# A change to a kernel

A Trainium2 kernel in raw Bass. Each change is traced through the code before it is run; then its result is given, and at the end why.

## The inputs

The reference program's inputs, by name, type and shape:

~~~text
x: float32 [1250, 512]
src: int32 [40000]
dst: int32 [40000]
edge_type_4: int32 [40000]
L0_gnn_self_W: float32 [512, 512]
L0_gnn_self_b: float32 [512]
L0_gnn_rel_W: float32 [4, 512, 512]
L0_gnn_rel_b: float32 [4, 512]
L0_gnn_ln1_w: float32 [512]
L0_gnn_ln1_b: float32 [512]
L0_gnn_W1: float32 [512, 1024]
L0_gnn_b1: float32 [1024]
L0_gnn_W2: float32 [1024, 512]
L0_gnn_b2: float32 [512]
L0_gnn_ln2_w: float32 [512]
L0_gnn_ln2_b: float32 [512]
L0_mix_Wq: float32 [512, 512]
L0_mix_bq: float32 [512]
L0_mix_Wk: float32 [512, 512]
L0_mix_bk: float32 [512]
L0_mix_Wv: float32 [512, 512]
L0_mix_bv: float32 [512]
L0_mix_Wp: float32 [512, 512]
L0_mix_bp: float32 [512]
L0_ffn_w_gate: float32 [1408, 512]
L0_ffn_w_up: float32 [1408, 512]
L0_ffn_w_down: float32 [512, 1408]
~~~

## The kernel

This version passes the check below. Parts that the changes do not touch are left out, as marked.

~~~python
from contextlib import ExitStack
import numpy as np
import concourse.bass as bass
from concourse import mybir
F32, F32R, F16, I32 = mybir.dt.float32, mybir.dt.float32r, mybir.dt.float16, mybir.dt.int32
ALU, ACT, AX = mybir.AluOpType, mybir.ActivationFunctionType, mybir.AxisListType
EPS = 1e-5
N, D, E, R, HEADS = 1250, 512, 40000, 4, 8
P = 128
T, NT = 10, 125
C = D // P
DH = D // HEADS
FF1, FFN = 2 * D, 1408
K1, KF = FF1 // P, FFN // P
GROUPS_PER_TILE, GW = 4, 32
# ... lines 16 to 18 left out
ROUND, HALF = 10, 5
# ... lines 20 to 24 left out
def program(nc, a, out):
# ... lines 26 to 28 left out
    with top:
        def sem(name):
            return top.enter_context(nc.semaphore(name))
        def tensors(stack):
            return lambda name, shape, dt=F32: stack.enter_context(nc.sbuf_tensor(name, shape, dt))
        bank = [top.enter_context(nc.psum_tensor(f"bank{i}", [P, 512], F32)) for i in range(8)]
        sb = tensors(top)
# ... lines 36 to 38 left out
        st = ExitStack()
        sb = tensors(st)
        ctxbd = sb("ctxbd", [P, 4, P])
        ksumbd = sb("ksumbd", [P, 4, P])
        st.close()
        sb = tensors(top)
# ... lines 45 to 52 left out
        st = ExitStack()
        sb = tensors(st)
        wrawA = [sb(f"wrawA{s}", [P, K1 * P]) for s in range(2)]
        tmpA = [sb(f"tmpA{s}", [P, CHW]) for s in range(2)]
        at = sb("at", [P, CHW])
# ... lines 58 to 64 stand in the diff
        qs = sb("qs", [P, 5, KF])
        low = ExitStack()
        sb = tensors(low)
        xn = sb("xn", [NT, T, D])
        qT = sb("qT", [P, C, N])
        st = ExitStack()
        sb = tensors(st)
        wstage = sb("wstage", [P, 3, C, D])
        ei = sb("ei", [P, 3, EB, P], I32)
# ... lines 74 to 77 left out
        gbi = sb("gbi", [P, G + 1], I32)
        tni = sb("tni", [P, EB], I32)
        tn = sb("tn", [P, EB])
        tnr = sb("tnr", [P, EB])
        ga = sb("ga", [P, G + 1])
        gv = sb("gv", [P, EB, 2, G + 1])
# ... lines 84 to 107 stand in the diff
        idx = sb("idx", [P, 2, HALF], I32)
        gb = sb("gb", [P, G + 1])
        bounds = sb("bounds", [1, 2 * (G + 1)], I32)
# ... lines 111 to 117 stand in the diff
        zero16 = sb("zero16", [P, D], F16)
        one16 = sb("one16", [P, 2], F16)
        ones = sb("ones", [P, 2])
# ... lines 121 to 124 left out
        rdeg = sb("rdeg", [NT, 1])
        st6 = sb("st6", [NT, 6])
        mv = sb("mv", [NT, 2])
        sd = sb("sd", [NT, 1])
        rs = sb("rs", [NT, 1])
        st.close()
        st = ExitStack()
        sb = tensors(st)
# ... lines 133 to 135 left out
        sb = tensors(up)
# ... lines 137 to 142 left out
        sb = tensors(st)
# ... lines 144 to 146 left out
        st = ExitStack()
        sb = tensors(st)
# ... lines 149 to 151 left out
        sb = tensors(up)
# ... lines 153 to 163 left out
        sb = tensors(st)
        whD, wlD = [sb("whD0", [P, KF * P], F32R)], [sb("wlD0", [P, KF * P], F32R)]
        outTD = sb("outTD", [P, N])
        whD.append(sb("whD1", [P, KF * P], F32R))
        wlD.append(sb("wlD1", [P, KF * P], F32R))
        wrawD = [wrawD0, sb("wrawD1", [P, KF * P])]
        wqD = [wqD0, sb("wqD1", [P, KF * P])]
        st.close()
# ... lines 172 to 175 left out
        def S(name):
            if name not in s:
                s[name] = sem(name)
            return s[name]
# ... lines 180 to 186 stand in the diff
            var_ready=1, sd_ready=1, x1_ready=1, soft_step=6, tail_step=7)
        def cur(name, i, k=1):
            return PER_TILE[name] * (i + 1) + k
        def prev(name, i):
            return PER_TILE[name] * (i + 1)
        def start_credit(eng, names):
            for n in names:
                eng.sem_inc(S(n), PER_TILE[n])
        def transposes(dst_bank, src_of, n, rows, cols, width):
            for c in range(n):
                last = nc.tensor.transpose(dst_bank[0:cols, c * width:c * width + rows], src_of(c), ident[0:rows, 0:rows])
            return last
        def bview(b, n, w):
            return b[:, 0:n * w].rearrange("p (c w) -> p c w", c=n)
        TS, QK, SPS, AGG, CTX = bank[1], (bank[2], bank[3]), bank[4], bank[5], (bank[6], bank[7])
        TP = bank[0]
        SUMT = (TS, bank[3], TS, TS)
        CNT = bank[0][:, 504:505]
        DEG = bank[0][0:NT, 506:508]
        MARK = bank[0][:, 508:509]
        CREDIT = 4
        PASS_COUNTS = dict(loaded=0) | {k: CREDIT for k in ("whi", "wlo", "mm", "wT", "quant", "outT", "backT", "backed", "used")}
        class Pass:
# ... lines 210 to 226 left out
            def cur(self, what, u, k=None):
                m = self.per[what]
                return u * m + (self.base[what] + (m if k is None else k))
            def prev(self, what, u):
                return u * self.per[what] + self.base[what]
# ... lines 232 to 241 left out
        TB = (bank[6], bank[7])
        XB = bank[3:6]
        MB = ((bank[0], bank[1], bank[2]), (bank[3], bank[4], bank[5]))
# ... lines 245 to 249 left out
        def f32(v):
            return v.bitcast(F32)
# ... lines 252 to 262 left out
        def _(sp):
            xv = x.rearrange("(t p) f -> p t f", p=NT)
            for h in range(2):
                ts = slice(h * T // 2, (h + 1) * T // 2)
                sp.dma_start(xn[0:112, ts, :], xv[0:112, ts, :]).then_inc(S(f"x_loaded{h}"), 16)
                sp.dma_start(xn[112:NT, ts, :], xv[112:NT, ts, :]).then_inc(S(f"x_loaded{h}"), 16)
            sp.wait_ge(S("epad"), 1)
            full = (EB - 1) * P
            rest = E // P - full
            for n, v in enumerate((src, dst, typ)):
                sp.dma_start(ei[:, n, 0:EB - 1, :], v[0:full * P].rearrange("(b t e) -> t b e", t=P, e=P)).then_inc(S("edges_loaded"), 16)
                sp.dma_start(ei[0:rest, n, EB - 1, :], v[full * P:(full + rest) * P].rearrange("(t e) -> t e", e=P)).then_inc(S("edges_loaded"), 16)
                sp.dma_start(ei[rest:rest + 1, n, EB - 1, 0:E % P], v[(full + rest) * P:E].rearrange("(t e) -> t e", t=1)).then_inc(S("edges_loaded"), 16)
            for n, m in enumerate(("q", "k", "v")):
                sp.dma_start(wstage[:, n, :, :], a["L0_mix_W" + m].rearrange("(b p) f -> p b f", p=P)).then_inc(S(f"w{m}_loaded"), 16)
            for n, v in (("bq", "L0_mix_bq"), ("bk", "L0_mix_bk"), ("bv", "L0_mix_bv"),
                         ("self_b", "L0_gnn_self_b"), ("ln1_w", "L0_gnn_ln1_w"), ("ln1_b", "L0_gnn_ln1_b")):
                sp.dma_start(bcast[n][:, :], a[v].rearrange("(o f) -> o f", o=1).broadcast_to([NT, D])).then_inc(S("biases_loaded"), 16)
            for r in range(R):
                sp.dma_start(relb[r * GW:(r + 1) * GW, :], a["L0_gnn_rel_b"][r:r + 1, :].broadcast_to([GW, D])).then_inc(S("biases_loaded"), 16)
            sp.dma_start(selfW[:, :, :], a["L0_gnn_self_W"].rearrange("(c p) f -> p c f", p=P)).then_inc(S("selfW_loaded"), 16)
            sp.dma_start(b1c[:, :], a["L0_gnn_b1"].rearrange("(c p) -> p c", p=P), allow_slow_non_contiguous=True).then_inc(S("biases_loaded"), 16)
            for h in range(2):
                ts = slice(h * T // 2, (h + 1) * T // 2)
                sp.wait_ge(S("xlo_ready"), (h + 1) * T // 2)
                sp.wait_ge(S("xhi_ready"), (h + 1) * T // 2)
                sp.dma_start(xg.rearrange("(t p) f -> p t f", p=NT)[:, ts, :], xgst[:, ts, :]).then_inc(xg_stored[h], 16)
            sp.wait_ge(S("wT_ps"), 3 * C)
            sp.wait_ge(S("bound_int"), 1)
            sp.wait_ge(S("edge_out"), 2)
            sp.wait_ge(S("consts_vec"), N_CONSTS)
            for k in range(2):
                sp.wait_ge(xg_stored[k], 16)
            for r in range(R):
                sp.wait_ge(S("group_done"), cur("group_done", 0, r + 1))
                sp.dma_start(relW[:, r * C:(r + 1) * C, :], a["L0_gnn_rel_W"][r].rearrange("(c p) f -> p c f", p=P)).then_inc(S("relW_loaded"), 16)
            def load(p, u, sl):
                sp.wait_ge(p.s(p.raw_free, sl), p.prev(p.raw_free, u))
# ... lines 301 to 303 left out
                sp.dma_start(dst_ap, p.src(u, sl)).then_inc(p.s("loaded", sl), 16)
            def load_pass(p):
                with sp.Fori(0, p.U) as u:
                    for sl in range(2):
# ... lines 308 to 313 stand in the diff
            sp.wait_ge(S("pair_ready"), W1.U)
            for sl in range(2):
                load(WP, 0, sl)
            for sl in range(2):
                sp.wait_ge(W2.s("wlo", sl), W2.cur("wlo", W2.U - 1))
            sp.dma_start(yx[0:112, :, :], xv[0:112, :, :]).then_inc(S("x_again"), 16)
            sp.dma_start(yx[112:NT, :, :], xv[112:NT, :, :]).then_inc(S("x_again"), 16)
            for sl in range(2):
                sp.wait_ge(W2.s("mm", sl), W2.cur("mm", W2.U - 1))
            for n in bcast2:
                sp.dma_start(bcast2[n][:, :], row("L0_mix_bp" if n == "bp" else "L0_gnn_" + n)).then_inc(S("bias2_loaded"), 16)
# ... lines 325 to 328 left out
            for sl in range(2):
                sp.wait_ge(GU.s("mm", sl), GU.cur("mm", GU.U - 1))
# ... lines 331 to 335 left out
            for o in range(2 * WD.U):
                sp.wait_ge(WD.s("backed", o % 2), WD.cur("backed", o // 2))
                sp.dma_start(ov[0:112, :, o * P:(o + 1) * P], yx[0:112, :, o * P:(o + 1) * P]).then_inc(S("out_stored"), 16)
                sp.dma_start(ov[112:NT, :, o * P:(o + 1) * P], yx[112:NT, :, o * P:(o + 1) * P]).then_inc(S("out_stored"), 16)
            sp.wait_ge(S("out_stored"), 16 * 4 * WD.U)
        @block.gpsimd
        def _(pool):
# ... lines 343 to 349 left out
            nc.gpsimd.iota(gbi[:, 0:G], pattern=[[NT, T], [GW, 4]], base=0, channel_multiplier=0).then_inc(S("consts_iota"), 1)
            nc.gpsimd.memset(gbi[:, G:G + 1], N).then_inc(S("consts_iota"), 1)
            nc.gpsimd.iota(tni[:, :], pattern=[[P, EB]], base=0, channel_multiplier=1).then_inc(S("consts_iota"), 1)
            nc.gpsimd.iota(ikey[:, :], pattern=[[KEY, R], [1, GW]], base=0, channel_multiplier=0).then_inc(S("consts_iota"), 1)
            nc.gpsimd.iota(gmi[:, :, :], pattern=[[-1, 4], [0, GW]], base=0, channel_multiplier=1).then_inc(S("consts_iota"), 1)
# ... lines 355 to 377 left out
            with pool.Fori(0, W1.U) as u:
                for sl in range(2):
                    for ch, (n0, n1) in enumerate(CH):
                        g = (bass.ds(2 * u + sl, 1), slice(n0, n1))
                        pool.wait_ge(S("phi"), 6 * u + (3 * sl + ch + 1))
                        G_.tensor_tensor(gl[:, g[0], g[1]].rearrange("p o n -> p (o n)"), tmpA[(3 * sl + ch) % 2][:, 0:n1 - n0],
                                         f32(gh[:, g[0], g[1]]).rearrange("p o n -> p (o n)"), ALU.subtract).then_inc(S("plo"), 1)
            pool.wait_ge(S("b2_loaded"), 16)
            pool.wait_ge(S("x1c_ps"), T)
            for t in range(T):
                G_.tensor_tensor(xn[:, t, :], xn[:, t, :], b2[:, :], ALU.add).then_inc(S("b2_added"), 1)
            for pr in range(C):
                pool.wait_ge(S("attn_hi"), pr + 1)
                G_.tensor_tensor(x1l[:, pr, :], qT[:, pr, :], f32(x1h[:, pr, :]), ALU.subtract).then_inc(S("attn_lo"), 1)
            pool.wait_ge(S("bias2_loaded"), 48)
            G_.tensor_tensor(bcast2["bp"][:, :], bcast2["bp"][:, :], bcast2["ln2_b"][:, :], ALU.add).then_inc(S("bias_sum"), 1)
            pool.wait_ge(S("bias_sum"), 1)
            def quantised(p, u, sl):
                pool.wait_ge(S("quant_step"), quant_at(p, u, sl, QSTEPS))
                w, wq = p.raw[sl][:, 0:p.K * P], p.q[sl][:, 0:p.K * P]
                G_.tensor_tensor(wq, wq, w, ALU.add).then_inc(p.s("quant", sl), 1)
            for t in range(T):
                pool.wait_ge(S("ln2_scaled"), t + 1)
                G_.tensor_tensor(xn[:, t, :], xn[:, t, :], bcast2["bp"][:, :], ALU.add).then_inc(S("ln2_ready"), 1)
            quantised(GU, 0, 0)
            quantised(GU, 0, 1)
            def gateup(u, last):
# ... lines 405 to 409 left out
                for ch, (n0, n1) in enumerate(CH):
                    pool.wait_ge(S("sil"), 3 * u + (ch + 1))
                    G_.tensor_tensor(hl[:, bass.ds(u, 1), n0:n1].rearrange("p o n -> p (o n)"), sg[ch][:, 0:n1 - n0],
                                     f32(hh[:, bass.ds(u, 1), n0:n1]).rearrange("p o n -> p (o n)"), ALU.subtract).then_inc(S("plo"), 1)
# ... lines 414 to 421 left out
        def _(act):
            start_credit(act, ["xs_ready", "xT_ready", "q_exp", "k_exp", "qT_saved", "S_saved", "ST_saved", "sd_ready"])
            pass_credit(act, ["whi", "outT", "used"])
            act.wait_ge(S("ln0_stats"), T + 1)
# ... lines 426 to 440 stand in the diff
                act.wait_ge(S("var_ready"), cur("var_ready", i))
                nc.scalar.activation(sd[:, :], mv[:, 1:2], ACT.Sqrt, bias=epsc[0:NT, 0:1]).then_inc(S("sd_ready"), 1)
            def tile(i, first):
                def save_S(j):
                    act.wait_ge(S("group_done"), cur("group_done", i, j + 1))
                    if j == 0:
                        act.wait_ge(S("cnt_ready"), prev("cnt_ready", i))
                    nc.scalar.copy(cntb[:, j:j + 1], CNT).then_inc(S("S_saved"), 1)
                    nc.scalar.activation(S_sb[:, j % 2, :], SPS[:, :], ACT.Copy, scale=1.0 / XSCALE).then_inc(S("S_saved"), 1)
                def save_ST(j):
                    act.wait_ge(S("ST_ps"), cur("ST_ps", i, j + 1))
                    nc.scalar.copy(ST[:, :, :, GW * j:GW * (j + 1)],
                                   SUMT[j][:, :].rearrange("p (c t d) -> p c t d", c=C, t=R)).then_inc(S("ST_saved"), 1)
                save_S(0)
# ... lines 455 to 461 stand in the diff
                save_ST(1)
                if not first:
                    tail_sd(i - 1)
                save_S(2)
                act.wait_ge(S("q_shift"), cur("q_shift", i))
                nc.scalar.activation(qf[:, :], qf[:, :], ACT.Exp).then_inc(S("q_exp"), 1)
                act.wait_ge(S("k_shift"), cur("k_shift", i))
# ... lines 469 to 472 left out
                nc.scalar.copy(qT[:, :, bass.ds(i * NT, NT)], bview(TP, C, NT)).then_inc(S("qT_saved"), 1)
# ... lines 474 to 480 left out
            act.wait_ge(S("x1_ready"), cur("x1_ready", T - 1))
            act.wait_ge(S("ctx_bd_ready"), 1)
            act.wait_ge(S("rel_done"), cur("rel_done", T - 1))
            def weights_hi(p, u, sl):
                for ci, (k0, k1) in enumerate(p.chunks):
# ... lines 486 to 491 left out
                    if ci == 0:
                        act.wait_ge(p.s("mm", sl), p.prev("mm", u))
                    nc.scalar.copy(p.h[sl][:, k0 * P:k1 * P], source).then_inc(p.s("whi", sl), 1)
# ... lines 495 to 546 left out
            def attention_hi(u, sl):
# ... lines 548 to 551 left out
                nc.scalar.copy(x1h[:, 2 * u + sl, :], qT[:, 2 * u + sl, :]).then_inc(S("attn_hi"), 1)
# ... lines 553 to 558 left out
            def beside_chain(p, u, sl):
                if p is WP and (u, sl) == (0, 0):
                    act.wait_ge(S("ln2_rs"), 1)
                    for t in range(T):
                        nc.scalar.activation(xn[:, t, :], xn[:, t, :], ACT.Copy, scale=lnrs[:, t:t + 1]).then_inc(S("ln2_scaled"), 1)
            pair_operands(0)
            weights_hi(W1, 0, 0)
            for t in range(T):
                act.wait_ge(S("x1c_ps"), t + 1)
                nc.scalar.copy(x1h[:, :, t * NT:(t + 1) * NT], bview(XB[t % 3], C, NT)).then_inc(S("x1c_hi"), 1)
# ... lines 569 to 573 left out
            for t in range(T):
                act.wait_ge(S("n3c_ps"), t + 1)
                nc.scalar.copy(nh[:, :, t * NT:(t + 1) * NT], bview(XB[t % 3], C, NT)).then_inc(S("n3c_hi"), 1)
# ... lines 577 to 579 left out
        def _(pe):
            pe.sem_inc(S("attn_ps"), 3)
            start_credit(pe, ["xnT_ps", "q_ps", "k_ps", "v_ps", "self_ps", "qT_ps", "ctx_done", "group_done", "ST_ps", "rel_done"])
            pe.sem_inc(S("slots_used"), ROUND)
            pass_credit(pe, ["mm", "wT", "backT"])
            pe.wait_ge(S("consts_iota"), 1)
            def weights_T(n):
                pe.wait_ge(S(f"w{'qkv'[n]}_loaded"), 16)
                for c in range(C):
# ... lines 589 to 597 stand in the diff
            pe.wait_ge(S("bound_val"), N_BOUND)
            W2G = 2 * (G + 1)
# ... lines 600 to 605 stand in the diff
            for b in CTX:
# ... lines 607 to 612 stand in the diff
                for r in range(r0, r1):
                    for c in range(C):
                        nc.tensor.matmul(AGG[0:NT, :], ST[:, c, r, 0:NT], relW[:, r * C + c, :], start=r + c == 0, stop=False)
            def relation_biases(i):
                pe.wait_ge(S("A_ready"), cur("A_ready", i))
                av = A[:, :, :].rearrange("p g d -> p (g d)")[:, 0:NT]
                nc.tensor.matmul(AGG[0:NT, :], av, relb[:, :], start=False, stop=True)
                nc.tensor.matmul(DEG, av, ones[:, :], start=True, stop=True, skip_group_check=True).then_inc(S("rel_done"), 1)
            def tile(i, first):
                def neighbours(j):
                    lo = pe.value_load(bounds[0:1, bass.ds(i * 4 + j, 1)], min_val=0, max_val=ETILES)
                    hi = pe.value_load(bounds[0:1, bass.ds(i * 4 + (j + G + 1), 1)], min_val=0, max_val=ETILES)
                    pe.wait_ge(S("S_saved"), 2 * (i * 4 + j) + 8)
                    nc.tensor.matmul(SPS[:, :], zero16[:, 0:P], zero16[:, :], start=True, stop=False, skip_group_check=True)
# ... lines 627 to 633 stand in the diff
                    with pe.Fori(lo, hi, ROUND) as tb:
                        m = pe.snap(n, min_val=0, max_val=G * 33)
                        for h in range(2):
                            pe.wait_ge(S("oh_ready"), m * 2 + (h + 3))
                            for k in range(HALF):
                                slot = HALF * h + k
                                pe.wait_ge(gathered[slot], m * 16 + 16)
                                nc.tensor.matmul(SPS[:, :], oh[:, h, k, :], ring[:, slot, 0:D], start=False, stop=False, skip_group_check=True)
                                nc.tensor.matmul(SPS[:, :], oh[:, h, k, :], ring[:, slot, D:2 * D], start=False, stop=False, skip_group_check=True)
                                nc.tensor.matmul(CNT, oh[:, h, k, :], one16[:, 0:1], start=False, stop=False,
                                                 skip_group_check=True).then_inc(S("slots_used"), 1)
                        pe.reg_add(n, n, 1)
                    nc.tensor.matmul(MARK, zero16[:, 0:P], zero16[:, 0:1], start=False, stop=True,
                                     skip_group_check=True).then_inc(S("group_done"), 1)
# ... lines 648 to 657 stand in the diff
                neighbours(1)
                pe.wait_ge(S("S_saved"), 2 * (i * 4 + 1) + 10)
                pe.wait_ge(S("xs_ready"), cur("xs_ready", i))
# ... lines 661 to 687 stand in the diff
                    last = nc.tensor.matmul(CTX[pr // 2][:, 130 * (pr % 2):130 * (pr % 2) + 130], kf[:, pr * P:(pr + 1) * P], vf[:, pr, :],
                                            start=False, stop=True, skip_group_check=True)
                last.then_inc(S("ctx_done"), 1)
# ... lines 691 to 696 left out
            with pe.Fori(1, T) as i:
                pe.wait_ge(S("ST_saved"), prev("ST_saved", i))
# ... lines 699 to 702 left out
            def to_columns(name, ready, ch):
                t0 = 0 if ch == 0 else -(-CH[ch - 1][1] // NT)
                t1_ = -(-CH[ch][1] // NT)
                for t in range(t0, t1_):
# ... lines 707 to 710 left out
                    transposes(XB[t % 3], lambda c: xn[:, t, c * P:(c + 1) * P], C, NT, P, NT).then_inc(S(name + "_ps"), 1)
                for part in ("_hi", "_lo"):
                    pe.wait_ge(S(name + part), t1_)
            def weights_T2(p, u, sl, part, before=None):
# ... lines 715 to 719 left out
                for ci, (k0, k1) in list(enumerate(p.chunks))[2 * part:2 * part + 2]:
# ... lines 721 to 733 left out
                    last = transposes(TB[b % 2], lambda c: w[sl][:, (k0 + c) * P:(k0 + c + 1) * P], k1 - k0, P, P, P)
# ... lines 735 to 745 left out
            def products(p, u, sl, before=nothing, amid=nothing, after=nothing):
                for ch, (n0, n1) in enumerate(CH):
# ... lines 748 to 755 left out
                    for kc in range(p.K):
                        ws = slice(kc * P, (kc + 1) * P)
                        for wgt, mov in ((p.h, p.act[0]), (p.h, p.act[1]), (p.l, p.act[0])):
                            last = nc.tensor.matmul(MB[sl][ch][:, 0:w], wgt[sl][:, ws], mov[:, kc, n0:n1],
# ... lines 760 to 767 left out
            def back(p, u, sl, part, weights):
# ... lines 769 to 780 left out
                for q, (t0, t1_) in list(enumerate(BACK))[2 * part:2 * part + 2]:
                    for t in range(t0, t1_):
                        last = nc.tensor.transpose(TB[q % 2][0:NT, (t - t0) * P:(t - t0 + 1) * P],
# ... lines 784 to 817 left out
            def x1_tile_ready(t):
                pe.wait_ge(S("x1_ready"), cur("x1_ready", t))
                if t == 2:
                    pe.wait_ge(S("y_ready"), cur("y_ready", T - 1))
# ... lines 822 to 834 left out
            pe.wait_ge(S("v_biased"), cur("v_biased", T - 1))
# ... lines 836 to 839 left out
            run(GU, (WD, 0, 0), before_gu)
            chain(DOWN, {WD: before_wd})
# ... lines 842 to 848 stand in the diff
            dve.sem_inc(S("attn_full"), 1)
            dve.sem_inc(S("quant_step"), QSTEPS)
# ... lines 851 to 864 left out
            const(V.tensor_copy(gmask[:, :, :], gmi[:, :, :]))
            dve.wait_ge(S("consts_vec"), 7)
            for q in range(4):
                quad = gmask[GW * q:GW * (q + 1), :, :]
                last = V.tensor_scalar(quad, quad, float(GW * q), None, ALU.is_equal)
            const(last)
# ... lines 871 to 877 stand in the diff
                V.bn_stats(lnst[:, t, :], xn[:, t, :]).then_inc(S("ln0_stats"), 1)
            dve.wait_ge(S("ln0_stats"), T)
            for t in range(T):
                last = V.bn_aggr(lnmv[:, t, :], lnst[:, t, :])
            last.then_inc(S("ln0_stats"), 1)
            dve.wait_ge(S("edges_loaded"), 16 * 9)
            V.scalar_tensor_tensor(ekey[:, :, :], ei[:, 2, :, :], float(KEY), ei[:, 1, :, :], ALU.mult, ALU.add).then_inc(S("edge_prep"), 1)
# ... lines 885 to 894 left out
            bound(V.tensor_scalar(emin[:, :], emin[:, :], 1.0 - GW, None, ALU.add), False)
            bound(V.tensor_scalar(tnr[:, :], tn[:, :], -1.0, 400.0, ALU.mult, ALU.add))
            for b in range(EB):
                bound(V.tensor_scalar(ga[:, :], gb[:, :], emin[:, b:b + 1], None, ALU.is_ge))
                bound(V.scalar_tensor_tensor(ga[:, :], gb[:, :], emax[:, b:b + 1], ga[:, :], ALU.is_le, ALU.mult))
                bound(V.tensor_scalar(gv[:, b, 0, :], ga[:, :], tnr[:, b:b + 1], None, ALU.mult), False)
                bound(V.scalar_tensor_tensor(gv[:, b, 1, :], ga[:, :], tn[:, b:b + 1], ga[:, :], ALU.mult, ALU.add))
# ... lines 902 to 905 left out
            for t in range(T):
                V.tensor_scalar(xn[:, t, :], xn[:, t, :], lnmv[:, t, 0:1], lnrs[:, t:t + 1], ALU.subtract, ALU.mult).then_inc(S("xn_rows"), 1)
            dve.wait_ge(S("edge_T"), 1)
            V.tensor_copy(keyT[:, :], bank[4][:, 0:EB * P]).then_inc(S("edge_out"), 1)
            V.tensor_copy(srcT[:, :], bank[5][:, 0:EB * P]).then_inc(S("edge_out"), 1)
            dve.wait_ge(S("bound_T"), 1)
            V.reduce_max(gm[:, :], bank[6][0:2 * (G + 1), 0:EB * P], AX.X).then_inc(S("bound_max"), 1)
            dve.wait_ge(S("bound_T"), 2)
            V.tensor_scalar(gr[:, :], bank[7][0:1, 0:2 * (G + 1)], -1.0, 400.0, ALU.mult, ALU.add).then_inc(S("bound_row"), 1)
            dve.wait_ge(S("bound_row"), 1)
            V.tensor_scalar(bounds[:, 0:G + 1], gr[:, 0:G + 1], float(ETILES - 1), None, ALU.min)
            V.tensor_copy(bounds[:, G + 1:], bank[7][0:1, G + 1:2 * (G + 1)]).then_inc(S("bound_int"), 1)
            for t in range(T):
# ... lines 919 to 924 stand in the diff
                lo = dve.value_load(bounds[0:1, bass.ds(g, 1)], min_val=0, max_val=ETILES)
                hi = dve.value_load(bounds[0:1, bass.ds(g + (G + 1), 1)], min_val=0, max_val=ETILES)
                m = dve.snap(n, min_val=0, max_val=G * 33)
                dve.wait_ge(S("oh_ready"), m * 2 + 2)
                V.tensor_scalar(iotaG[:, :], iotaK[:, :], gb[:, bass.ds(g, 1)], None, ALU.add).then_inc(S("iotaG_ready"), 1)
                with dve.Fori(lo, hi, ROUND) as tb:
                    m = dve.snap(n, min_val=0, max_val=G * 33)
                    for h in range(2):
                        dve.wait_ge(S("slots_used"), m * ROUND + HALF * (h + 1))
                        dve.wait_ge(S("iotaG_ready"), g + 1)
                        V.tensor_tensor(oh[:, h, :, :], iotaG[:, :].rearrange("p (o c) -> p o c", o=1).broadcast_to([P, HALF, P]),
                                        keyT[:, bass.ds(tb + HALF * h, HALF)].rearrange("p (k o) -> p k o", o=1).broadcast_to([P, HALF, P]),
                                        ALU.is_equal).then_inc(S("oh_ready"), 1)
                    dve.reg_add(n, n, 1)
            dve.wait_ge(S("edge_out"), 2)
            dve.wait_ge(S("bound_int"), 1)
            for k in range(2):
# ... lines 942 to 947 stand in the diff
            def over(v):
                return v[:, :].rearrange("p (h o) -> p h o", o=1).broadcast_to([NT, HEADS, DH])
            def tail(i):
                dve.wait_ge(S("rel_done"), cur("rel_done", i))
                V.tensor_scalar(rdeg[:, :], DEG[:, 0:1], 1.0, None, ALU.max).then_inc(S("tail_step"), 1)
# ... lines 953 to 972 stand in the diff
                    dve.wait_ge(S(name + "_ps"), cur(name + "_ps", i))
                    V.tensor_tensor(z[:, :], b[0:NT, :], bcast["b" + name][:, :], ALU.add).then_inc(S(name + "_biased"), 1)
# ... lines 975 to 977 left out
                    V.tensor_tensor(heads(z), heads(z), over(mx), ALU.subtract).then_inc(S(name + "_shift"), 1)
                def normed(name, z, sm, k):
# ... lines 980 to 984 left out
                    V.tensor_tensor(heads(z), heads(z), over(sm), ALU.mult).then_inc(S(name + "_soft"), 1)
                onehots(i * 4 + 1)
# ... lines 987 to 992 stand in the diff
                dve.wait_ge(S("ctx_done"), prev("ctx_done", i))
                shifted(QK[1], "k", kf, mxk, 2)
                normed("q", qf, smq, 3)
                normed("k", kf, smk, 5)
                onehots(i * 4 + 4)
                dve.wait_ge(S("v_ps"), cur("v_ps", i))
# ... lines 999 to 1004 stand in the diff
                dve.wait_ge(S("S_saved"), cur("S_saved", i, 8))
                V.transpose(cntT[:, :], cntb[:, :]).then_inc(S("cnt_ready"), 1)
                dve.wait_ge(S("cnt_ready"), cur("cnt_ready", i))
                V.tensor_tensor(A[:, :, :], gmask[:, :, :], cntT[:, :].rearrange("p (o d) -> p o d", o=1).broadcast_to([P, 4, GW]),
                                ALU.mult).then_inc(S("A_ready"), 1)
# ... lines 1010 to 1014 left out
            for pr in range(4):
                o = 130 * (pr % 2)
                V.tensor_tensor(ctxbd[:, pr, :], CTX[pr // 2][:, o:o + P], bmask[:, :], ALU.mult)
                last = V.tensor_scalar(ksumbd[:, pr, :], bmask[:, :], CTX[pr // 2][:, o + P:o + P + 1], None, ALU.mult)
            last.then_inc(S("ctx_bd_ready"), 1)
            def columns_lo(name, hi, lo, t):
                dve.wait_ge(S(name + "_hi"), t + 1)
                nodes = slice(t * NT, (t + 1) * NT)
                V.tensor_tensor(lo[:, :, nodes], bview(XB[t % 3], C, NT), f32(hi[:, :, nodes]), ALU.subtract).then_inc(S(name + "_lo"), 1)
            def weights_lo(p, u, sl):
                for ci, (k0, k1) in enumerate(p.chunks):
                    dve.wait_ge(p.s("whi", sl), p.cur("whi", u, ci + 1))
                    source = TB[tb_of(p, sl, ci)][:, 0:(k1 - k0) * P] if p.transposed else p.raw[sl][:, 0:p.K * P]
                    V.tensor_tensor(p.l[sl][:, k0 * P:k1 * P], source, f32(p.h[sl][:, k0 * P:k1 * P]), ALU.subtract).then_inc(p.s("wlo", sl), 1)
            def quantise(p, u, sl):
# ... lines 1030 to 1034 left out
                if not (isinstance(u, int) and u == 0):
                    dve.wait_ge(p.s("wT", sl), p.prev("wT", u))
# ... lines 1037 to 1040 left out
                V.tensor_scalar(qs[:, 1, 0:K], qs[:, 0, 0:K], 1.0 / P, EPS, ALU.mult, ALU.add).then_inc(step, 1)
                dve.wait_ge(step, at_step(2))
                for n, m in enumerate((0.5, -0.5, -1.0)):
                    V.tensor_scalar(qs[:, 2 + n, 0:K], qs[:, 1, 0:K], m, None, ALU.mult).then_inc(step, 1)
                dve.wait_ge(step, at_step(5))
                for k, g in groups:
                    last = V.tensor_scalar(wq[:, g], w[:, g], qs[:, 2, k:k + 1], None, ALU.is_gt)
                last.then_inc(step, 1)
                dve.wait_ge(step, at_step(6))
                for k, g in groups:
                    last = V.scalar_tensor_tensor(wq[:, g], w[:, g], qs[:, 3, k:k + 1], wq[:, g], ALU.is_lt, ALU.subtract)
                last.then_inc(step, 1)
                dve.wait_ge(step, at_step(7))
                for k, g in groups:
                    last = V.scalar_tensor_tensor(wq[:, g], wq[:, g], qs[:, 4, k:k + 1], w[:, g], ALU.mult, ALU.subtract)
# ... lines 1056 to 1196 left out
~~~

## The check

Each version is built for the chip and then run in the instruction-level simulator with its race detector on. The run must end, and the outputs must be finite and agree with the reference within bounds. A version can fail by a data race, a semaphore race, a deadlock, NaN or inf, wrong values, a read of memory that it has not written, or a refusal by the build. The simulator fills memory that was never written with NaN and refuses most reads of bytes that still belong to an earlier tile.

## Change 1, to the kernel above

~~~diff
--- before.py
+++ after.py
@@ -58,7 +58,9 @@
         b2 = sb("b2", [NT, D])
         st.close()
         st = ExitStack()
-        xgst = tensors(st)("xgst", [NT, T, 2 * D], F16)
+        sb = tensors(st)
+        wqkvl = [sb(f"wqkvl{c}", [P, 3, D], F32R) for c in range(C - 1)]
+        xs = sb("xs", [NT, D])
         st.close()
         sb = tensors(top)
         yx = sb("yx", [NT, T, D])
@@ -84,24 +86,27 @@
         gm = sb("gm", [2 * (G + 1), 1])
         gr = sb("gr", [1, 2 * (G + 1)])
         ikey = sb("ikey", [P, P], I32)
+        gmi = sb("gmi", [P, 4, GW], I32)
+        xgst = sb("xgst", [NT, T, 2 * D], F16)
         st.close()
         st = ExitStack()
         sb = tensors(st)
         ST = sb("ST", [P, C, R, P])
         S_sb = sb("S_sb", [P, 2, D])
         t1 = sb("t1", [NT, D])
-        y1 = sb("y1", [NT, D])
         qf = sb("qf", [NT, D])
         kf = sb("kf", [NT, D])
         relW = sb("relW", [P, R * C, D])
         vf = sb("vf", [NT, 4, 130])
-        wqkv = sb("wqkv", [P, C, 3, D])
+        ring = sb("ring", [P, ROUND, 2 * D], F16)
+        wqkvh = sb("wqkvh", [P, C, 3, D], F32R)
+        wqkvl.append(sb("wqkvl3", [P, 3, D], F32R))
         selfW = sb("selfW", [P, C, D])
-        ring = sb("ring", [P, ROUND, 2 * D], F16)
         bcast = {n: sb("b_" + n, [NT, D]) for n in ("bq", "bk", "bv", "self_b", "ln1_w", "ln1_b")}
         relb = sb("relb", [P, D])
-        xs = sb("xs", [NT, D])
         xT = sb("xT", [P, C, NT])
+        xTh = sb("xTh", [P, C, NT], F32R)
+        xTl = sb("xTl", [P, C, NT], F32R)
         oh = sb("oh", [P, 2, HALF, P], F16)
         keyT = sb("keyT", [P, EB * P])
         srcT = sb("srcT", [P, EB * P], I32)
@@ -111,7 +116,6 @@
         iotaK = sb("iotaK", [P, P])
         iotaG = sb("iotaG", [P, P])
         gmask = sb("gmask", [P, 4, GW])
-        gmi = sb("gmi", [P, 4, GW], I32)
         cntb = sb("cntb", [P, GW])
         cntT = sb("cntT", [P, GW])
         A = sb("A", [P, 4, GW])
@@ -180,7 +184,7 @@
         xg_stored = [S("xg_stored0"), S("xg_stored1")]
         gathered = [S(f"gathered{k}") for k in range(ROUND)]
         PER_TILE = dict(
-            xs_ready=1, xnT_ps=1, xT_ready=1, q_ps=1, k_ps=1, v_ps=1, self_ps=1,
+            xs_ready=1, xnT_ps=1, xT_ready=2, xTl_ready=1, q_ps=1, k_ps=1, v_ps=1, self_ps=1,
             q_biased=1, k_biased=1, v_biased=1, self_added=1, q_shift=1, k_shift=1, q_exp=1, k_exp=1,
             q_soft=1, k_soft=1, qT_ps=1, qT_saved=1, ctx_done=1,
             group_done=4, S_saved=8, ST_ps=4, ST_saved=4, cnt_ready=1, A_ready=1, rel_done=1, y_ready=1,
@@ -308,6 +312,8 @@
                         load(p, u, sl)
             def row(v):
                 return a[v].rearrange("(o f) -> o f", o=1).broadcast_to([NT, D])
+            sp.wait_ge(S("v_ps"), cur("v_ps", T - 1))
+            sp.wait_ge(S("rel_done"), cur("rel_done", T - 2))
             sp.dma_start(b2[:, :], row("L0_gnn_b2")).then_inc(S("b2_loaded"), 16)
             load_pass(W1)
             load_pass(W2)
@@ -426,15 +432,15 @@
             nc.scalar.activation(lnsd[:, :], lnmv[:, :, 1], ACT.Sqrt, bias=epsc[0:NT, 0:1]).then_inc(S("ln0_sd"), 1)
             def save_w(n, c):
                 act.wait_ge(S("wT_ps"), n * C + c + 1)
-                nc.scalar.copy(wqkv[:, c, n, :], bank[(n * C + c) % 4][:, :]).then_inc(S("wT_saved"), 1)
-            for n in range(2):
-                for c in range(C):
-                    save_w(n, c)
+                nc.scalar.copy(wqkvh[:, c, n, :], bank[(n * C + c) % 4][:, :]).then_inc(S("wT_saved"), 1)
+            for c in range(C):
+                save_w(0, c)
             for t in range(T):
                 act.wait_ge(S("xn_rows"), t + 1)
                 nc.scalar.activation(xgst[:, t, 0:D], xn[:, t, :], ACT.Identity, scale=XSCALE).then_inc(S("xhi_ready"), 1)
-            for c in range(C):
-                save_w(2, c)
+            for n in range(1, 3):
+                for c in range(C):
+                    save_w(n, c)
             def copy_rows(t):
                 nc.scalar.copy(xs[:, :], xn[:, bass.ds(t, 1), :].rearrange("p o f -> p (o f)")).then_inc(S("xs_ready"), 1)
             def tail_sd(i):
@@ -455,7 +461,11 @@
                 save_S(1)
                 act.wait_ge(S("xnT_ps"), cur("xnT_ps", i))
                 act.wait_ge(S("self_ps"), prev("self_ps", i))
+                act.wait_ge(S("xTl_ready"), prev("xTl_ready", i))
                 nc.scalar.copy(xT[:, :, :], bview(TP, C, NT)).then_inc(S("xT_ready"), 1)
+                act.wait_ge(S("v_ps"), prev("v_ps", i))
+                act.wait_ge(S("xT_ready"), cur("xT_ready", i, 1))
+                nc.scalar.copy(xTh[:, :, :], xT[:, :, :]).then_inc(S("xT_ready"), 1)
                 if not first:
                     act.wait_ge(S("rel_done"), cur("rel_done", i - 1))
                 save_ST(0)
@@ -589,9 +599,9 @@
                     k = n * C + c
                     if k >= 4:
                         pe.wait_ge(S("wT_saved"), k - 3)
+                        pe.wait_ge(S("wTl_saved"), k - 3)
                     transposes(bank[k % 4], lambda b: wstage[:, n, b, c * P:(c + 1) * P], C, P, P, P).then_inc(S("wT_ps"), 1)
             weights_T(0)
-            weights_T(1)
             pe.wait_ge(S("edge_prep"), 2)
             transposes(bank[4], lambda b: ekey[:, b, :], EB, P, P, P)
             transposes(bank[5], lambda b: esrc[:, b, :], EB, P, P, P).then_inc(S("edge_T"), 1)
@@ -600,6 +610,7 @@
             transposes(bank[6], lambda b: gv[:, b, :, :].rearrange("p a g -> p (a g)"), EB, P, W2G, P).then_inc(S("bound_T"), 1)
             pe.wait_ge(S("bound_max"), 1)
             nc.tensor.transpose(bank[7][0:1, 0:W2G], gm[:, 0:1], ident[0:W2G, 0:W2G]).then_inc(S("bound_T"), 1)
+            weights_T(1)
             weights_T(2)
             pe.wait_ge(S("consts_vec"), N_CONSTS)
             pe.wait_ge(S("bound_int"), 1)
@@ -607,6 +618,7 @@
                 nc.tensor.matmul(b[:, :], zero16[:, 0:P], zero16[:, :], start=True, stop=True, skip_group_check=True)
             pe.wait_ge(S("edge_out"), 2)
             pe.wait_ge(S("wT_saved"), 3 * C)
+            pe.wait_ge(S("wTl_saved"), 3 * C)
             n = pe.alloc_register("agg_round")
             pe.reg_mov(n, 0)
             def relations(i, r0, r1):
@@ -627,7 +639,7 @@
                     if j == 0:
                         pe.wait_ge(S("qT_saved"), prev("qT_saved", i))
                     if j == 2:
-                        pe.wait_ge(S("xT_ready"), cur("xT_ready", i))
+                        pe.wait_ge(S("xT_ready"), cur("xT_ready", i, 1))
                         if not first:
                             pe.wait_ge(S("y_ready"), cur("y_ready", i - 1))
                     nc.tensor.matmul(CNT, zero16[:, 0:P], zero16[:, 0:1], start=True, stop=False, skip_group_check=True)
@@ -648,10 +660,15 @@
                 def sums_T(j):
                     pe.wait_ge(S("S_saved"), 2 * (i * 4 + j) + 10)
                     transposes(SUMT[j], lambda c: S_sb[:, j % 2, c * P:(c + 1) * P], C, P, P, P).then_inc(S("ST_ps"), 1)
-                def project(b, w, name):
+                def project(b, n, name):
                     for c in range(C):
-                        last = nc.tensor.matmul(b[0:NT, :], xT[:, c, :], w(c), start=c == 0, stop=c == C - 1)
+                        for k, (xp, w) in enumerate(((xTh, wqkvh[:, c, n, :]), (xTl, wqkvh[:, c, n, :]), (xTh, wqkvl[c][:, n, :]))):
+                            last = nc.tensor.matmul(b[0:NT, :], xp[:, c, :], w, start=c + k == 0, stop=c == C - 1 and k == 2)
                     last.then_inc(S(name), 1)
+                def project_self(b):
+                    for c in range(C):
+                        last = nc.tensor.matmul(b[0:NT, :], xT[:, c, :], selfW[:, c, :], start=c == 0, stop=c == C - 1)
+                    last.then_inc(S("self_ps"), 1)
                 neighbours(0)
                 if not first:
                     relations(i - 1, 0, R // 2)
@@ -661,27 +678,28 @@
                 transposes(TP, lambda c: xs[:, c * P:(c + 1) * P], C, NT, P, NT).then_inc(S("xnT_ps"), 1)
                 if not first:
                     relations(i - 1, R // 2, R)
-                    pe.wait_ge(S("xT_ready"), cur("xT_ready", i))
+                    pe.wait_ge(S("xT_ready"), cur("xT_ready", i, 1))
                     relation_biases(i - 1)
                 pe.wait_ge(S("ST_saved"), prev("ST_saved", i))
                 sums_T(0)
                 pe.wait_ge(S("self_added"), prev("self_added", i))
                 sums_T(1)
                 neighbours(2)
-                pe.wait_ge(S("xT_ready"), cur("xT_ready", i))
+                pe.wait_ge(S("xT_ready"), cur("xT_ready", i, 2))
+                pe.wait_ge(S("xTl_ready"), cur("xTl_ready", i))
                 pe.wait_ge(S("v_biased"), prev("v_biased", i))
-                project(QK[0], lambda c: wqkv[:, c, 0, :], "q_ps")
+                project(QK[0], 0, "q_ps")
                 pe.wait_ge(S("ST_saved"), cur("ST_saved", i, 2))
-                project(QK[1], lambda c: wqkv[:, c, 1, :], "k_ps")
+                project(QK[1], 1, "k_ps")
                 sums_T(2)
                 neighbours(3)
                 pe.wait_ge(S("q_biased"), cur("q_biased", i))
-                project(QK[0], lambda c: wqkv[:, c, 2, :], "v_ps")
+                project(QK[0], 2, "v_ps")
                 pe.wait_ge(S("q_soft"), cur("q_soft", i))
                 pe.wait_ge(S("S_saved"), 2 * (i * 4 + 3) + 10)
                 transposes(TP, lambda c: qf[:, c * P:(c + 1) * P], C, NT, P, NT).then_inc(S("qT_ps"), 1)
                 pe.wait_ge(S("k_biased"), cur("k_biased", i))
-                project(QK[1], lambda c: selfW[:, c, :], "self_ps")
+                project_self(QK[1])
                 pe.wait_ge(S("k_soft"), cur("k_soft", i))
                 pe.wait_ge(S("v_biased"), cur("v_biased", i))
                 for pr in range(4):
@@ -842,7 +860,7 @@
         @block.vector
         def _(dve):
             V = nc.vector
-            start_credit(dve, ["q_biased", "k_biased", "v_biased", "self_added", "q_shift", "k_shift", "q_soft", "k_soft",
+            start_credit(dve, ["xTl_ready", "q_biased", "k_biased", "v_biased", "self_added", "q_shift", "k_shift", "q_soft", "k_soft",
                                "cnt_ready", "A_ready", "y_ready", "var_ready", "x1_ready", "soft_step", "tail_step"])
             dve.sem_inc(S("oh_ready"), 2)
             dve.sem_inc(S("attn_nd"), 1)
@@ -871,7 +889,6 @@
             dve.wait_ge(S("consts_mem"), 2)
             V.memset(bmask[0:DH, 0:DH], 1.0)
             const(V.memset(bmask[DH:P, DH:P], 1.0))
-            V.memset(vf[:, :, P:130], 1.0)
             for t in range(T):
                 if t % (T // 2) == 0:
                     dve.wait_ge(S(f"x_loaded{t // (T // 2)}"), 32)
@@ -919,6 +936,11 @@
                 dve.wait_ge(S("xhi_ready"), t + 1)
                 V.scalar_tensor_tensor(xgst[:, t, D:2 * D], xn[:, t, :], XSCALE, xgst[:, t, 0:D],
                                        ALU.mult, ALU.subtract).then_inc(S("xlo_ready"), 1)
+            for n in range(3):
+                for c in range(C):
+                    dve.wait_ge(S("wT_saved"), n * C + c + 1)
+                    V.tensor_tensor(wqkvl[c][:, n, :], bank[(n * C + c) % 4][:, :], f32(wqkvh[:, c, n, :]),
+                                    ALU.subtract).then_inc(S("wTl_saved"), 1)
             n = dve.alloc_register("onehot_round")
             dve.reg_mov(n, 0)
             def onehots(g):
@@ -942,6 +964,7 @@
                 dve.wait_ge(xg_stored[k], 16)
             dve.wait_ge(S("wT_ps"), 3 * C)
             dve.wait_ge(S("biases_loaded"), 16 * 11)
+            V.memset(vf[:, :, P:130], 1.0)
             onehots(0)
             def heads(v):
                 return v[:, :].rearrange("p (h e) -> p h e", h=HEADS)
@@ -953,20 +976,20 @@
                 dve.wait_ge(S("tail_step"), cur("tail_step", i, 2))
                 V.reciprocal(rdeg[:, :], rdeg[:, :]).then_inc(S("tail_step"), 1)
                 dve.wait_ge(S("tail_step"), cur("tail_step", i, 3))
-                V.scalar_tensor_tensor(y1[:, :], AGG[0:NT, :], rdeg[:, 0:1], t1[:, :], ALU.mult, ALU.add).then_inc(S("y_ready"), 1)
+                V.scalar_tensor_tensor(t1[:, :], AGG[0:NT, :], rdeg[:, 0:1], t1[:, :], ALU.mult, ALU.add).then_inc(S("y_ready"), 1)
                 dve.wait_ge(S("y_ready"), cur("y_ready", i))
-                V.bn_stats(st6[:, :], y1[:, :]).then_inc(S("tail_step"), 1)
+                V.bn_stats(st6[:, :], t1[:, :]).then_inc(S("tail_step"), 1)
                 dve.wait_ge(S("tail_step"), cur("tail_step", i, 4))
                 dve.sem_inc(S("dve_passed"), 1)
                 V.bn_aggr(mv[:, :], st6[:, :]).then_inc(S("var_ready"), 1)
                 dve.wait_ge(S("sd_ready"), cur("sd_ready", i))
                 V.reciprocal(rs[:, :], sd[:, :]).then_inc(S("tail_step"), 1)
                 dve.wait_ge(S("tail_step"), cur("tail_step", i, 5))
-                V.tensor_scalar(y1[:, :], y1[:, :], mv[:, 0:1], rs[:, 0:1], ALU.subtract, ALU.mult).then_inc(S("tail_step"), 1)
+                V.tensor_scalar(t1[:, :], t1[:, :], mv[:, 0:1], rs[:, 0:1], ALU.subtract, ALU.mult).then_inc(S("tail_step"), 1)
                 dve.wait_ge(S("tail_step"), cur("tail_step", i, 6))
-                V.tensor_tensor(y1[:, :], y1[:, :], bcast["ln1_w"][:, :], ALU.mult).then_inc(S("tail_step"), 1)
+                V.tensor_tensor(t1[:, :], t1[:, :], bcast["ln1_w"][:, :], ALU.mult).then_inc(S("tail_step"), 1)
                 dve.wait_ge(S("tail_step"), cur("tail_step", i, 7))
-                V.tensor_tensor(xn[:, bass.ds(i, 1), :].rearrange("p o f -> p (o f)"), y1[:, :], bcast["ln1_b"][:, :],
+                V.tensor_tensor(xn[:, bass.ds(i, 1), :].rearrange("p o f -> p (o f)"), t1[:, :], bcast["ln1_b"][:, :],
                                 ALU.add).then_inc(S("x1_ready"), 1)
             def tile(i, first):
                 def shifted(b, name, z, mx, k):
@@ -987,6 +1010,9 @@
                 onehots(i * 4 + 2)
                 if not first:
                     tail(i - 1)
+                dve.wait_ge(S("v_ps"), prev("v_ps", i))
+                dve.wait_ge(S("xT_ready"), cur("xT_ready", i, 2))
+                V.tensor_tensor(xTl[:, :, :], xT[:, :, :], f32(xTh[:, :, :]), ALU.subtract).then_inc(S("xTl_ready"), 1)
                 onehots(i * 4 + 3)
                 dve.wait_ge(S("qT_ps"), prev("qT_ps", i))
                 shifted(QK[0], "q", qf, mxq, 1)
@@ -999,6 +1025,8 @@
                 V.tensor_tensor(vf[:, :, 0:P], QK[0][0:NT, :].rearrange("p (a b) -> p a b", a=4),
                                 bcast["bv"][:, :].rearrange("p (a b) -> p a b", a=4), ALU.add).then_inc(S("v_biased"), 1)
                 dve.wait_ge(S("self_ps"), cur("self_ps", i))
+                if not first:
+                    dve.wait_ge(S("x1_ready"), cur("x1_ready", i - 1))
                 V.tensor_tensor(t1[:, :], QK[1][0:NT, :], bcast["self_b"][:, :], ALU.add).then_inc(S("self_added"), 1)
                 dve.wait_ge(S("self_added"), cur("self_added", i))
                 V.tensor_tensor(t1[:, :], t1[:, :], xn[:, bass.ds(i, 1), :].rearrange("p o f -> p (o f)"), ALU.add).then_inc(S("tail_step"), 1)
~~~

### Trace

1. The hunks, in order.
 - SBUF: `xgst` leaves the region later given to `yx`; `wqkvl0..2` and `xs` take it. `gmi` and `xgst` go to the end of the staging stack. `y1` and `wqkv` go; `ring` moves; `wqkvh`, `wqkvl3`, `xTh`, `xTl` arrive.
 - `PER_TILE`: `xT_ready=2`, new `xTl_ready=1`.
 - SP: two waits before the `b2` load.
 - ACT: `save_w` writes `wqkvh`, reordered around the `xgst` rows; an `xTh` copy is added.
 - PE: new `wTl_saved` waits, `weights_T(1)` later, `project` with three products, `project_self`.
 - DVE: credit for `xTl_ready`, a `wqkvl` loop, later `vf` memset, `y1` becomes `t1`, an `xTl` subtract, an `x1_ready` wait.

2. Top overlay. `wqkvl0..2` are 3 × 6144 = 18432 B and `xs` is 2048 B, 20480 in all. Old `xgst` was 10 × 1024 × 2 = 20480 and `yx` is 10 × 512 × 4 = 20480. The region does not grow. `wrawA`, `tmpA`, `at` and `b2` alias it. Can SP's `b2` or W1 load land on live weights? SP now waits `cur("v_ps", T-1)` = 11, which PE reaches after the last product reading `wqkvl`; `xs` was read earlier by the transposes that feed the same tile. ACT's later part waits `rel_done` of T-1, after those reads too. `yx` is loaded after W2. Ordered.

3. Staging overlay. The staging stack is `wstage` 24576, `ei` 4608, about 3100 for the left-out lines (key, source, minima and maxima, by their uses), then about 2700 of small tensors through `gmi`. So `xgst` sits near 35000 to 55500. The main stack: `ST` to 8192, `S_sb` 12288, `t1` 14336, `qf` 16384, `kf` 18432, `relW` 51200, `vf` 53280, `ring` 73760, `wqkvh` 98336. So `xgst` overlaps `relW`, `vf` and the start of `ring`.
 - `relW`: SP waits both `xg_stored` and `consts_vec` N_CONSTS first, which also covers `gmi`.
 - `vf`: the memset now follows `dve.wait_ge(xg_stored[k], 16)`. At its old place it would have hit the staging bytes.
 - `ring`: its gathers read `xg` in DRAM, which exists only after those stores; the pool's lines are left out.
 - `wqkvh`, `bcast`, `selfW`, `relb`, written early, begin at 73760 or above. Clear of staging.

4. Space. Net growth of the main stack: +6144 (`wqkvl3`) + 4000 (`xTh`, `xTl`) − 2048 (`y1`) − 2048 (`xs`) − 512 (`gmi`) = 5536 B. The main stack sums to about 142700; with `xn` 20480, `qT` 20000, `yx` 20480 and `qs` 220 that is about 203900. The Trainium skill's SBUF page gives about 208 KiB, 212992 B. The left-out top tensors must fit in about 9 KB; the total cannot be closed, and no printed line exceeds the limit.

5. Weight preparation. Is there a cycle? PE: `weights_T(0)` fills banks 0 to 3 with no waits (k<4). It then does the edge and bound transposes, needing only DVE edge and bound work. ACT saves k=0..3, then `xgst` rows after `xn_rows`. DVE issues the first bound work, `xn_rows`, the rest of the bound work, the lo rows, then its `wqkvl` loop: trip 0 waits `wT_saved` 1, already met. PE k=4 waits `wT_saved` ≥ 1 and `wTl_saved` ≥ 1; k=7 needs 4 and 4; k=11 needs 8 and 8, supplied by ACT k=7 and DVE k=7. No cycle.
 Bank access: ACT reads bank k%4, DVE reads it only after `wT_saved` k+1, PE rewrites it only after both. ACT may meanwhile read the next bank, a different one. `CNT` and `QK` use of banks 0, 2 and 3 follows `wTl_saved` 3C.

6. `xT` counters. ACT credits `xT_ready` with 2. Tile 0: the xT copy makes 3 = `cur(0,1)`, the xTh copy 4 = `cur(0,2)`. Tile 5: 13 and 14. Tile 9: 21 and 22. `xTl_ready` credit is 1; `prev(0)` = 1 passes, tile 1 needs 2, which is tile 0's subtract. ACT overwrites `xT` after `self_ps` and `xTl_ready` of the previous tile, and `xTh` after its `v_ps`; DVE overwrites `xTl` after the same `v_ps`. Every reader is covered. The same-engine read of `xT` for `xTh` has its own wait.

7. Does the new DVE subtract stall the ring? Tile i: ACT does both copies before waiting `rel_done(i-1)`. PE needs only the first copy for `relation_biases(i-1)`, then `sums_T(0)`, `sums_T(1)`, `neighbours(2)`. DVE runs `onehots(4i+2)`, `tail(i-1)`, then `xTl`. `tail` needs `sd_ready`, which ACT gives after `save_ST(1)`; that needs `sums_T(1)`, which precedes any `xTl` wait on PE. PE waits `xTl_ready` only after `neighbours(2)`, whose one-hots are issued before the subtract. `onehots(4i+3)` follows, with its slots freed by `neighbours(2)`. No cycle.

8. `t1` for `y1`. Tail increments: the `t1` add 2 above the credit chain's start, then maximum and reciprocal; the combined product waits for step 3, as before. `bn_stats` waits `y_ready`; normalise waits step 5, after `bn_stats`; the weight product waits 6, the final add 7. The next write of `t1` in tile i comes after `x1_ready(i-1)`, explicitly waited. Correction: the add, maximum and reciprocal are increments one to three, not "2 above"; the total remains 7.

9. Operands. `wqkvl` and `xTl` are DVE subtractions with at most one PSUM input, the form of `weights_lo`. Each `project` matmul pairs F32R with F32R; 3 × 4 products, start at c+k=0, stop at c=3, k=2, output 512 columns, one bank. The tiny lo·lo product is dropped, below fp32-scale bounds. `vf`'s ones are written before PE reads them, in DVE order ahead of `v_biased`, the arrangement being a later completion on the same FIFO engine.

10. Forecast. The riskiest new access is `vf` and `ring` over `xgst`; `xg_stored` orders `vf`, and the ring's gathers depend on the same stores. The remaining doubt is space and the left-out pool lines. No printed line leads to a failure, so a pass is expected.

Verdict before the run: it passes the check (chance of passing: 80 in 100).

### Result

The version passed the check.

## Why change 1 passed

A near version failed with a data race:

~~~text
RaceCondition: Single-core race (core 0)
WRITE(xgst) without proper synchronization with prior op WRITE(wqkvh) which is Activation instruction #2, but this WRITE is only synchronized with Activation instructions through #1.
Prior Instruction I-562 : ACT TensorCopy wait:S[wT_ps]>=1 out=[dt.float32r@wqkvh_set:[[6144, 128], [1, 512]]] in=[dt.float32@bank0_set:[[512, 128], [1, 512]]]  update:S[wT_saved]++1
Current Instruction I-588 : ACT Activation wait:S[xn_rows]>=10 out=[dt.float16@xgst_set+9216:[[10240, 125], [1, 512]]] in=[dt.float32@xn_set+4608:[[5120, 125], [1, 512]], 0, 1024, 0] func=ActivationFunctionType.Identity  update:S[xhi_ready]++1
~~~

From that version to this one (the hunks that bear on the fault; 4 others are left out):

~~~diff
--- before.py
+++ after.py
@@ -99,8 +99,8 @@
         relW = sb("relW", [P, R * C, D])
         vf = sb("vf", [NT, 4, 130])
+        ring = sb("ring", [P, ROUND, 2 * D], F16)
         wqkvh = sb("wqkvh", [P, C, 3, D], F32R)
         wqkvl.append(sb("wqkvl3", [P, 3, D], F32R))
         selfW = sb("selfW", [P, C, D])
-        ring = sb("ring", [P, ROUND, 2 * D], F16)
         bcast = {n: sb("b_" + n, [NT, D]) for n in ("bq", "bk", "bv", "self_b", "ln1_w", "ln1_b")}
         relb = sb("relb", [P, D])
@@ -890,5 +890,4 @@
             V.memset(bmask[0:DH, 0:DH], 1.0)
             const(V.memset(bmask[DH:P, DH:P], 1.0))
-            V.memset(vf[:, :, P:130], 1.0)
             for t in range(T):
                 if t % (T // 2) == 0:
@@ -966,4 +965,5 @@
             dve.wait_ge(S("wT_ps"), 3 * C)
             dve.wait_ge(S("biases_loaded"), 16 * 11)
+            V.memset(vf[:, :, P:130], 1.0)
             onehots(0)
             def heads(v):
~~~

The tightest place is the overlay of `xgst`, in the staging stack, with the main stack. Counting printed shapes, `vf` ends at 53280 B. `xgst` starts near 34984 (some staging lines are left out) and ends near 55464.

In the near version `wqkvh` followed `vf`, so it began at 53280. The hi half of row 9 of `xgst` begins near 34984 + 18432 = 53416, inside it, while row 8's hi half ends near 52392. The message agrees: the write to `xgst_set+9216` (fp16 elements, 18432 B), waiting `xn_rows>=10`, meets the `wqkvh` copy I-562. No wait joined the two ACT writes; the rule, from the message, is that the later one was synchronised only through ACT instruction #1. The row would also likely have overwritten converted weights.

Now `ring` stands there and `wqkvh` starts at 53280 + 20480 = 73760, clear of `xgst`. The ring's gathers presumably read the stored `xg`; the gathers and their Pool waits are not printed. `vf`, at 51200 to 53280, also lies under `xgst`; its memset now follows `dve.wait_ge(xg_stored[k], 16)`. The message does not name that pair. In the near version the memset came before the `xn_rows` increments on the same engine, so the likely fault there is not a race but ones overwritten by the later rows of `xgst`; no run shows it.

On a chip. No chip run of this version is shown, and a pass in the simulator leaves that open.

The trace in hindsight. Step 3 decided it: it placed `xgst` over `relW`, `vf` and the start of `ring`, with `wqkvh` at 73760, and it saw why the memset moved. One false step: step 5 says PE "fills banks 0 to 3 with no waits (k<4)"; `weights_T` first waits for `w{'qkv'[n]}_loaded` at 16, though SP's printed loads make no cycle of it. Step 3's ring order rests on left-out Pool lines, step 4's total on left-out tensors, and step 9's "below fp32-scale bounds" is a guess about the check. The pass settles these for the check: the space fits, the ring is ordered, the values agree.

To carry over. When a change moves tensors between stacks that share bytes, add up the offsets and, for each early-written tensor under a staging buffer, find the wait that puts its write after the buffer's last use, even on one engine.
